# A change to a kernel

A Trainium2 kernel in Tile. Each change is traced through the code before it is run; then its result is given, and at the end why.

## The inputs

From the reference program:

~~~python
kernel_name = 'mk_seq_preln_d2_jaxref_r4_5d5b9b'
~~~

The reference program's inputs, by name, type and shape:

~~~text
L0_attn_x: float32 [8, 1024, 256]
L0_attn_Wq: float32 [256, 256]
L0_attn_bq: float32 [256]
L0_attn_Wk: float32 [256, 256]
L0_attn_bk: float32 [256]
L0_attn_Wv: float32 [256, 256]
L0_attn_bv: float32 [256]
L0_attn_Wp: float32 [256, 256]
L0_attn_bp: float32 [256]
L0_ffn_gate_w: float32 [8, 256]
L0_ffn_w_up: float32 [8, 768, 256]
L0_ffn_w_down: float32 [8, 256, 384]
L0_ffn_sg_gate: float32 [384, 256]
L0_ffn_sg_up: float32 [384, 256]
L0_ffn_sg_down: float32 [256, 384]
L1_attn_Wq: float32 [256, 256]
L1_attn_bq: float32 [256]
L1_attn_Wk: float32 [256, 256]
L1_attn_bk: float32 [256]
L1_attn_Wv: float32 [256, 256]
L1_attn_bv: float32 [256]
L1_ffn_weight: float32 [256, 256]
L1_ffn_alpha: float32 [1]
L1_ffn_bias: float32 [256]
~~~

## The kernel

This version passes the check below.

~~~python
from contextlib import ExitStack
import concourse.bass as bass
import concourse.tile as tile
from concourse import mybir
from concourse.masks import make_identity
from concourse._compat import with_exitstack
F32 = mybir.dt.float32
U32 = mybir.dt.uint32
AF = mybir.ActivationFunctionType
ALU = mybir.AluOpType
AX = mybir.AxisListType
PSUM = bass.MemoryType.PSUM
B, S, D = 8, 1024, 256
H, HD = 16, 16
NT = S // 128
NE = 8
HALF = 384
NF = HALF // 128
EPS = 1e-5
BIG = 1e30
BQ0, BK0, BQ1, BK1, ALPHA, NCOL = 0, 4, 6, 10, 12, 13
BV0, BP0, BV1, BT1 = 0, 1, 2, 3
@with_exitstack
def seq_kernel(
    ctx: ExitStack,
    tc: tile.TileContext,
    x_in: bass.AP,
    wq0: bass.AP,
    wk0: bass.AP,
    wv0: bass.AP,
    wp0: bass.AP,
    gate: bass.AP,
    w_up: bass.AP,
    w_down: bass.AP,
    wq1: bass.AP,
    wk1: bass.AP,
    wv1: bass.AP,
    wt1: bass.AP,
    cols: bass.AP,
    rows: bass.AP,
    out: bass.AP,
):
    nc = tc.nc
    const = ctx.enter_context(tc.tile_pool(name="const", bufs=1))
    work = ctx.enter_context(tc.tile_pool(name="work", bufs=1))
    small = ctx.enter_context(tc.tile_pool(name="small", bufs=2))
    ps_s = ctx.enter_context(tc.tile_pool(name="ps_s", bufs=4, space=PSUM))
    ps_t = ctx.enter_context(tc.tile_pool(name="ps_t", bufs=2, space=PSUM))
    ps_o = ctx.enter_context(tc.tile_pool(name="ps_o", bufs=2, space=PSUM))
    def psum_s():
        return ps_s.tile([128, 512], F32, tag="s", name="pss")
    def psum_t():
        return ps_t.tile([128, 512], F32, tag="t", name="pst")
    def psum_o():
        return ps_o.tile([128, 512], F32, tag="o", name="pso")
    def load_x(b):
        x = work.tile([128, NT, D], F32, tag="x", name="x", bufs=2)
        src = x_in[b].rearrange("(t p) d -> p t d", p=128)
        for i in range(4):
            nc.sync.dma_start(x[:, 2 * i : 2 * i + 2, :], src[:, 2 * i : 2 * i + 2, :])
        return x
    def resident(src, name):
        t = const.tile(list(src.shape), F32, name=name)
        nc.sync.dma_start(t, src)
        return t
    x_next = load_x(0)
    wq = [resident(wq0, "wq0_sb")]
    wk = [resident(wk0, "wk0_sb")]
    wv = [resident(wv0, "wv0_sb")]
    cols_sb = resident(cols, "cols_sb")
    rows_sb = const.tile([128, 4, D], F32, name="rows_sb")
    nc.sync.dma_start(rows_sb, rows.partition_broadcast(128))
    wp_sb = resident(wp0, "wp0_sb")
    gate_sb = resident(gate, "gate_sb")
    up_sb, down_sb = [], []
    for e in range(NE + 1):
        up_sb.append(resident(w_up[e], f"up{e}_sb"))
        down_sb.append(resident(w_down[e], f"down{e}_sb"))
    wq.append(resident(wq1, "wq1_sb"))
    wk.append(resident(wk1, "wk1_sb"))
    wv.append(resident(wv1, "wv1_sb"))
    wt_sb = resident(wt1, "wt1_sb")
    ident = const.tile([128, 128], F32, name="ident")
    make_identity(nc, ident)
    ones = const.tile([128, 128], F32, name="ones")
    nc.gpsimd.memset(ones, 1.0)
    neg_half = const.tile([128, NT], F32, name="neg_half")
    nc.gpsimd.memset(neg_half, -0.5)
    iota8 = const.tile([128, NE], F32, name="iota8")
    nc.gpsimd.iota(
        iota8, [[1, NE]], base=0, channel_multiplier=0, allow_small_or_imprecise_dtypes=True
    )
    mask0 = const.tile([128, 384], F32, name="mask0")
    nc.gpsimd.memset(mask0, 0.0)
    nc.gpsimd.affine_select(
        out=mask0[:, 0:128], in_=mask0[:, 0:128], compare_op=ALU.is_ge, fill=-BIG,
        base=0, pattern=[[1, 128]], channel_multiplier=-1,
    )
    nc.gpsimd.affine_select(
        out=mask0[:, 256:384], in_=mask0[:, 256:384], compare_op=ALU.is_ge, fill=-BIG,
        base=0, pattern=[[-1, 128]], channel_multiplier=1,
    )
    mask_mid = const.tile([128, 384], F32, name="mask_mid")
    nc.gpsimd.memset(mask_mid, 0.0)
    nc.gpsimd.memset(mask_mid[64:128, 128:192], -BIG)
    nc.gpsimd.memset(mask_mid[0:64, 320:384], -BIG)
    mask_edge = const.tile([128, 384], F32, name="mask_edge")
    nc.gpsimd.memset(mask_edge, 0.0)
    nc.gpsimd.memset(mask_edge[0:64, 128:256], -BIG)
    nc.gpsimd.memset(mask_edge[64:128, 256:384], -BIG)
    def ternary():
        part = small.tile([128, 1], F32, tag="tern", name="part")
        nc.vector.tensor_reduce(part, wt_sb, AX.XY, ALU.add, apply_absolute_value=True)
        ps = psum_o()
        nc.tensor.matmul(ps[:, 0:1], lhsT=ones, rhs=part, start=True, stop=True)
        mean = small.tile([128, 1], F32, tag="mean", name="mean")
        nc.vector.tensor_scalar(mean, ps[:, 0:1], 1.0 / (D * D), None, ALU.mult)
        delta = small.tile([128, 2], F32, tag="delta", name="delta")
        nc.vector.tensor_scalar(delta[:, 0:1], mean, 0.7, None, ALU.mult)
        nc.vector.tensor_scalar(delta[:, 1:2], mean, -0.7, None, ALU.mult)
        alpha = cols_sb[:, ALPHA : ALPHA + 1]
        for c in range(2):
            neg = small.tile([128, D], F32, tag="ao", name="neg")
            w = wt_sb[:, c, :]
            nc.vector.tensor_scalar(neg, w, delta[:, 1:2], alpha, ALU.is_lt, ALU.mult)
            nc.vector.tensor_scalar(w, w, delta[:, 0:1], alpha, ALU.is_gt, ALU.mult)
            nc.vector.tensor_tensor(w, w, neg, ALU.subtract)
    def norm_transposed(x, key_order):
        stats = small.tile([128, NT, 6], F32, tag="stats", name="stats")
        mv = small.tile([128, NT, 2], F32, tag="mv", name="mv")
        for j in range(NT):
            nc.vector.bn_stats(stats[:, j, :], x[:, j, :])
            nc.vector.bn_aggr(mv[:, j, :], stats[:, j, :])
        var = small.tile([128, NT], F32, tag="var", name="var")
        nc.vector.tensor_scalar(var, mv[:, :, 1], EPS, None, ALU.add)
        rstd = small.tile([128, NT], F32, tag="rstd", name="rstd")
        nc.gpsimd.tensor_tensor(rstd, var, neg_half, ALU.pow)
        xnT = work.tile([128, 2, S], F32, tag="xnT", name="xnT")
        for jp in range(NT // 2):
            ps = psum_t()
            pv = ps.rearrange("p (c j t) -> p c j t", c=2, j=2)
            for jj in range(2):
                j = 2 * jp + jj
                xn = small.tile([128, D], F32, tag="xn", name="xn")
                nc.vector.tensor_scalar(
                    xn, x[:, j, :], mv[:, j, 0:1], rstd[:, j : j + 1], ALU.subtract, ALU.mult
                )
                for c in range(2):
                    nc.tensor.transpose(pv[:, c, jj, :], xn[:, c * 128 : (c + 1) * 128], ident)
            pc = ps.rearrange("p (c t) -> p c t", c=2)
            if not key_order:
                pieces = [(0, 256, jp * 256)]
            elif jp == 0:
                pieces = [(0, 64, 0), (64, 256, 128)]
            elif jp == NT // 2 - 1:
                pieces = [(0, 192, 832), (192, 256, 64)]
            else:
                pieces = [(0, 256, jp * 256 + 64)]
            for lo, hi, to in pieces:
                nc.scalar.copy(xnT[:, :, to : to + hi - lo], pc[:, :, lo:hi])
        return xnT
    def qkv(xnT, layer):
        scale = 1.0 / 16.0 if layer == 0 else 0.25
        bq, bk, bv = ((BQ0, BK0, BV0), (BQ1, BK1, BV1))[layer]
        q = work.tile([128, 2, 2, S], F32, tag="q", name="q")
        k = work.tile([128, 2, S], F32, tag="k", name="k")
        v = work.tile([128, NT, H, HD + 1], F32, tag="v", name="v")
        nc.gpsimd.memset(v[:, :, :, HD : HD + 1], 1.0)
        for c in range(2):
            f = slice(c * 128, (c + 1) * 128)
            for half in range(2):
                t = slice(half * 512, (half + 1) * 512)
                for par in range(2):
                    ps = psum_s()
                    for kc in range(2):
                        nc.tensor.matmul(
                            ps, lhsT=wq[layer][:, kc, par, f], rhs=xnT[:, kc, t],
                            start=(kc == 0), stop=(kc == 1),
                        )
                    if layer == 0:
                        pieces = [(0, 512, half * 512)]
                    elif half == 0:
                        pieces = [(0, 128, 0), (128, 192, 960), (192, 512, 128)]
                    else:
                        pieces = [(0, 512, 448)]
                    i = bq + par * 2 + c
                    for lo, hi, to in pieces:
                        nc.vector.tensor_scalar(
                            q[:, par, c, to : to + hi - lo], ps[:, lo:hi],
                            cols_sb[:, i : i + 1], scale, ALU.add, ALU.mult,
                        )
                ps = psum_s()
                for kc in range(2):
                    nc.tensor.matmul(
                        ps, lhsT=wk[layer][:, kc, f], rhs=xnT[:, kc, t],
                        start=(kc == 0), stop=(kc == 1),
                    )
                nc.scalar.activation(
                    k[:, c, t], ps, AF.Identity, bias=cols_sb[:, bk + c : bk + c + 1], scale=1.0
                )
        bvv = rows_sb[:, bv, :].rearrange("p (h d) -> p h d", h=H)
        for j in range(NT):
            ps = psum_o()
            for kc in range(2):
                nc.tensor.matmul(
                    ps[:, 0:D], lhsT=xnT[:, kc, j * 128 : (j + 1) * 128], rhs=wv[layer][:, kc, :],
                    start=(kc == 0), stop=(kc == 1),
                )
            nc.vector.tensor_tensor(
                v[:, j, :, 0:HD], ps[:, 0:D].rearrange("p (h d) -> p h d", h=H), bvv, ALU.add
            )
        return q, k, v
    copies = [0]
    def spread_copy(dst, src):
        copies[0] += 1
        if copies[0] % 2:
            nc.vector.tensor_copy(dst, src)
        else:
            nc.scalar.copy(dst, src)
    def runs(tiles):
        found = []
        for n, kt in enumerate(tiles):
            if found and found[-1][1] + found[-1][2] == kt * 128:
                found[-1][2] += 128
            else:
                found.append([n * 128, kt * 128, 128])
        return found
    def scores(q, k, qt, tiles, mask, heads):
        nmax = small.tile([128, len(heads), 3], F32, tag="nmax", name="nmax", bufs=3)
        got = []
        for i, h in enumerate(heads):
            c, r, par = h // 8, (h % 8) // 2, h % 2
            rs = slice(32 * r, 32 * r + 32)
            qs = q[rs, par, c, qt * 128 : (qt + 1) * 128]
            parts = [tiles[n : n + 4] for n in range(0, len(tiles), 4)]
            pss, ps_p = [], []
            for part in parts:
                ps = psum_s()
                for at, key, n in runs(part):
                    nc.tensor.matmul(
                        ps[:, at : at + n], lhsT=qs, rhs=k[rs, c, key : key + n],
                        start=True, stop=True,
                    )
                pss.append(ps)
            if mask is not None:
                n = 128 * len(tiles)
                p = work.tile([128, 512], F32, tag="p", name="p", bufs=5)
                nc.vector.tensor_tensor_reduce(
                    out=p[:, 0:n], in0=pss[0][:, 0:n], in1=mask, scale=-1.0, scalar=3e38,
                    op0=ALU.add, op1=ALU.min, accum_out=nmax[:, i, 0:1],
                )
                nc.scalar.activation(
                    p[:, 0:n], p[:, 0:n], AF.Exp, bias=nmax[:, i, 0:1], scale=-1.0
                )
                ps_p.append(p)
            else:
                for m, ps in enumerate(pss):
                    nc.vector.tensor_reduce(
                        nmax[:, i, 1 + m : 2 + m], ps, AX.X, ALU.max, negate=True
                    )
                nc.vector.tensor_tensor(
                    nmax[:, i, 0:1], nmax[:, i, 1:2], nmax[:, i, 2:3], ALU.min
                )
                for ps in pss:
                    p = work.tile([128, 512], F32, tag="p", name="p", bufs=5)
                    nc.scalar.activation(p, ps, AF.Exp, bias=nmax[:, i, 0:1], scale=1.0)
                    ps_p.append(p)
            got.append((h, parts, ps_p))
        return got
    def weighted(po, v, got):
        for h, parts, ps_p in got:
            for m, (part, p) in enumerate(zip(parts, ps_p)):
                n = len(part)
                pt = psum_t()
                for i in range(n):
                    nc.tensor.transpose(
                        pt[:, i * 128 : (i + 1) * 128], p[:, i * 128 : (i + 1) * 128], ident
                    )
                pT = work.tile([128, 512], F32, tag="pT", name="pT", bufs=3)
                spread_copy(pT[:, 0 : n * 128], pt[:, 0 : n * 128])
                for i, kt in enumerate(part):
                    nc.tensor.matmul(
                        po[:, h, :], lhsT=pT[:, i * 128 : (i + 1) * 128], rhs=v[:, kt, h, :],
                        start=(m == 0 and i == 0),
                        stop=(m == len(parts) - 1 and i == n - 1),
                    )
    ORDER = [8 * c + 2 * r + par for c in range(2) for par in range(2) for r in range(4)]
    def attention(q, k, v, plan, finish):
        waiting = None
        outs = {}
        def drain(qt, first, last, got):
            if first:
                outs[qt] = psum_o()
            po = outs[qt][:, 0 : H * (HD + 1)].rearrange("p (h d) -> p h d", h=H)
            weighted(po, v, got)
            if last:
                rsum = small.tile([128, H, 1], F32, tag="rsum", name="rsum")
                nc.vector.reciprocal(rsum, po[:, :, HD : HD + 1])
                ao = small.tile([128, D], F32, tag="ao", name="ao")
                nc.vector.tensor_tensor(
                    ao.rearrange("p (h d) -> p h d", h=H), po[:, :, 0:HD],
                    rsum.to_broadcast([128, H, HD]), ALU.mult,
                )
                del outs[qt]
                finish(qt, ao)
        for qt, tiles, mask in plan:
            size = 4 if mask is not None else 1
            for n in range(0, H, size):
                got = scores(q, k, qt, tiles, mask, ORDER[n : n + size])
                if waiting is not None:
                    drain(*waiting)
                waiting = (qt, n == 0, n + size == H, got)
        drain(*waiting)
    def attention0(x):
        xnT = norm_transposed(x, False)
        bp = rows_sb[:, BP0, :].unsqueeze(1).to_broadcast([128, NT, D])
        nc.gpsimd.tensor_tensor(x, x, bp, ALU.add)
        q, k, v = qkv(xnT, 0)
        def finish(qt, ao):
            pt = psum_t()
            for c in range(2):
                nc.tensor.transpose(
                    pt[:, c * 128 : (c + 1) * 128], ao[:, c * 128 : (c + 1) * 128], ident
                )
            aoT = small.tile([128, D], F32, tag="aoT", name="aoT")
            nc.scalar.copy(aoT, pt[:, 0:D])
            ps = psum_o()
            for c in range(2):
                nc.tensor.matmul(
                    ps[:, 0:D], lhsT=aoT[:, c * 128 : (c + 1) * 128], rhs=wp_sb[:, c, :],
                    start=(c == 0), stop=(c == 1),
                )
            nc.vector.tensor_tensor(x[:, qt, :], ps[:, 0:D], x[:, qt, :], ALU.add)
        plan = []
        for qt in range(NT):
            lo, hi = max(0, qt - 1), min(NT, qt + 2)
            at = (lo - qt + 1) * 128
            plan.append((qt, list(range(lo, hi)), mask0[:, at : at + (hi - lo) * 128]))
        attention(q, k, v, plan, finish)
    def experts0(x):
        xnT = norm_transposed(x, False)
        pl = psum_o()
        for j in range(NT):
            for kc in range(2):
                nc.tensor.matmul(
                    pl[:, j * NE : (j + 1) * NE], lhsT=xnT[:, kc, j * 128 : (j + 1) * 128],
                    rhs=gate_sb[:, kc, :], start=(kc == 0), stop=(kc == 1),
                )
        lg = small.tile([128, NT, NE], F32, tag="lg", name="lg", bufs=1)
        nc.vector.tensor_copy(lg.rearrange("p t e -> p (t e)"), pl[:, 0 : NT * NE])
        top = small.tile([128, NT, 8], F32, tag="top", name="top", bufs=1)
        idx = small.tile([128, NT, 8], U32, tag="idx", name="idx", bufs=1)
        for j in range(NT):
            nc.vector.max(top[:, j, :], lg[:, j, :])
            nc.vector.max_index(idx[:, j, :], top[:, j, :], lg[:, j, :])
        idf = small.tile([128, NT, 2], F32, tag="idf", name="idf", bufs=1)
        nc.vector.tensor_copy(idf, idx[:, :, 0:2])
        w = small.tile([128, NT, 2], F32, tag="w", name="w", bufs=1)
        ex = small.tile([128, NT, 1], F32, tag="ex", name="ex", bufs=1)
        den = small.tile([128, NT, 1], F32, tag="den", name="den", bufs=1)
        nc.vector.tensor_tensor(ex, top[:, :, 1:2], top[:, :, 0:1], ALU.subtract)
        nc.scalar.activation(ex, ex, AF.Exp)
        nc.vector.tensor_scalar(den, ex, 1.0, 2.0, ALU.add, ALU.mult)
        nc.vector.reciprocal(w[:, :, 0:1], den)
        nc.vector.tensor_tensor(w[:, :, 1:2], w[:, :, 0:1], ex, ALU.mult)
        comb = small.tile([128, NT, NE], F32, tag="comb", name="comb", bufs=1)
        sec = small.tile([128, NT, NE], F32, tag="sec", name="sec", bufs=1)
        io = iota8.unsqueeze(1).to_broadcast([128, NT, NE])
        for n, to in ((0, comb), (1, sec)):
            nc.vector.tensor_tensor(
                to, io, idf[:, :, n : n + 1].to_broadcast([128, NT, NE]), ALU.is_equal
            )
            nc.vector.tensor_tensor(
                to, to, w[:, :, n : n + 1].to_broadcast([128, NT, NE]), ALU.mult
            )
        nc.vector.tensor_tensor(comb, comb, sec, ALU.add)
        def up(e, half):
            t = slice(half * 512, (half + 1) * 512)
            hs = []
            for fc in range(NF):
                pair = []
                for part in range(2):
                    ps = psum_s()
                    f0 = part * HALF + fc * 128
                    for kc in range(2):
                        nc.tensor.matmul(
                            ps, lhsT=up_sb[e][:, kc, f0 : f0 + 128], rhs=xnT[:, kc, t],
                            start=(kc == 0), stop=(kc == 1),
                        )
                    pair.append(ps)
                th = work.tile([128, 512], F32, tag="th", name="th", bufs=2)
                nc.scalar.activation(th, pair[0], AF.Tanh, scale=0.5)
                h = work.tile([128, 512], F32, tag="h", name="h", bufs=4)
                nc.vector.scalar_tensor_tensor(h, th, 1.0, pair[0], ALU.add, ALU.mult)
                nc.vector.tensor_tensor(h, h, pair[1], ALU.mult)
                hs.append(h)
            return hs
        def down(e, half, hs):
            for jj in range(4):
                j = half * 4 + jj
                ps = psum_o()
                for fc in range(NF):
                    nc.tensor.matmul(
                        ps[:, 0:D], lhsT=hs[fc][:, jj * 128 : (jj + 1) * 128],
                        rhs=down_sb[e][:, fc, :], start=(fc == 0), stop=(fc == NF - 1),
                    )
                by = 0.5 if e == NE else comb[:, j, e : e + 1]
                nc.vector.scalar_tensor_tensor(
                    x[:, j, :], ps[:, 0:D], by, x[:, j, :], ALU.mult, ALU.add
                )
        for e in range(NE + 1):
            for half in range(2):
                down(e, half, up(e, half))
    def attention1(x):
        xnT = norm_transposed(x, True)
        q, k, v = qkv(xnT, 1)
        def finish(qt, ao):
            if 0 < qt < NT - 1:
                nc.vector.tensor_tensor(x[:, qt, :], x[:, qt, :], ao, ALU.add)
            else:
                low, high = (0, NT - 1) if qt == 0 else (NT - 1, 0)
                for t, ps in ((low, slice(0, 64)), (high, slice(64, 128))):
                    nc.vector.tensor_tensor(x[ps, t, :], x[ps, t, :], ao[ps, :], ALU.add)
        plan = [(0, list(range(NT)), None)]
        for qt in range(1, NT - 1):
            plan.append((qt, [0, qt, qt + 1], mask_mid))
        plan.append((NT - 1, [0, 1, NT - 1], mask_edge))
        attention(q, k, v, plan, finish)
    def ternary1(x, b):
        xnT = norm_transposed(x, False)
        bt = rows_sb[:, BT1, :].unsqueeze(1).to_broadcast([128, NT, D])
        nc.gpsimd.tensor_tensor(x, x, bt, ALU.add)
        dst = out[b].rearrange("(t p) d -> p t d", p=128)
        for j in range(NT):
            ps = psum_o()
            for kc in range(2):
                nc.tensor.matmul(
                    ps[:, 0:D], lhsT=xnT[:, kc, j * 128 : (j + 1) * 128], rhs=wt_sb[:, kc, :],
                    start=(kc == 0), stop=(kc == 1),
                )
            nc.vector.tensor_tensor(x[:, j, :], ps[:, 0:D], x[:, j, :], ALU.add)
            if j % 2:
                nc.sync.dma_start(dst[:, j - 1 : j + 1, :], x[:, j - 1 : j + 1, :])
    for b in range(B):
        x = x_next
        if b + 1 < B:
            x_next = load_x(b + 1)
        attention0(x)
        if b == 0:
            ternary()
        experts0(x)
        attention1(x)
        ternary1(x, b)
def _laid_out(i):
    import numpy as np
    def kxn(w):
        return np.ascontiguousarray(w.T.reshape(w.shape[1] // 128, 128, w.shape[0]).transpose(1, 0, 2))
    odd = (np.arange(D) // HD) % 2 == 1
    def by_parity(w):
        t = kxn(w)
        a = np.zeros((128, 2, 2, D), w.dtype)
        a[:, :, 0, ~odd] = t[:, :, ~odd]
        a[:, :, 1, odd] = t[:, :, odd]
        return a
    up = np.concatenate(
        [i["L0_ffn_w_up"], np.concatenate([i["L0_ffn_sg_gate"], i["L0_ffn_sg_up"]])[None]]
    )
    down = np.concatenate([i["L0_ffn_w_down"], i["L0_ffn_sg_down"][None]])
    cols = np.zeros((NCOL, 128), np.float32)
    for at_q, at_k, bq, bk in (
        (BQ0, BK0, i["L0_attn_bq"], i["L0_attn_bk"]),
        (BQ1, BK1, i["L1_attn_bq"], i["L1_attn_bk"]),
    ):
        for par in range(2):
            row = np.zeros(D, np.float32)
            row[odd == (par == 1)] = bq[odd == (par == 1)]
            cols[at_q + 2 * par : at_q + 2 * par + 2] = row.reshape(2, 128)
        cols[at_k : at_k + 2] = bk.reshape(2, 128)
    cols[ALPHA] = np.broadcast_to(i["L1_ffn_alpha"], (128,))
    return {
        "x": np.ascontiguousarray(i["L0_attn_x"]),
        "wq0": by_parity(i["L0_attn_Wq"]),
        "wk0": kxn(i["L0_attn_Wk"]),
        "wv0": kxn(i["L0_attn_Wv"]),
        "wp0": kxn(i["L0_attn_Wp"]),
        "gate": kxn(i["L0_ffn_gate_w"]),
        "w_up": np.stack([kxn(w) for w in up]),
        "w_down": np.stack([kxn(w) for w in down]),
        "wq1": by_parity(i["L1_attn_Wq"]),
        "wk1": kxn(i["L1_attn_Wk"]),
        "wv1": kxn(i["L1_attn_Wv"]),
        "wt1": kxn(i["L1_ffn_weight"]),
        "cols": np.ascontiguousarray(cols.T),
        "rows": np.stack(
            [i["L0_attn_bv"], i["L0_attn_bp"], i["L1_attn_bv"], i["L1_ffn_bias"]]
        ),
    }
def kernel(**inputs):
    import numpy as _np
    import concourse.bacc as _bacc
    import concourse.tile as _tile
    from concourse import mybir as _mybir
    from concourse.bass_utils import run_bass_kernel_spmd as _run
    laid = _laid_out({n: _np.asarray(a) for n, a in inputs.items()})
    nc = _bacc.Bacc("TRN2", target_bir_lowering=False, num_devices=1)
    arrays, args = {}, []
    for name, a in laid.items():
        arrays[f"in_{name}_dram"] = a
        args.append(
            nc.dram_tensor(
                f"in_{name}_dram", a.shape, _mybir.dt.from_np(a.dtype), kind="ExternalInput"
            ).ap()
        )
    args.append(nc.dram_tensor("out_0_dram", (B, S, D), F32, kind="ExternalOutput").ap())
    with _tile.TileContext(nc) as tc:
        seq_kernel(tc, *args)
    r = _run(nc, [arrays], core_ids=[0])
    return r.results[0]["out_0_dram"]
~~~

## The check

Each version is built for the chip and then run in the instruction-level simulator with its race detector on. The run must end, and the outputs must be finite and agree with the reference within bounds. A version can fail by a data race, a semaphore race, a deadlock, NaN or inf, wrong values, a read of memory that it has not written, or a refusal by the build. The simulator fills memory that was never written with NaN and refuses most reads of bytes that still belong to an earlier tile. Tile gives a tile its slot at its first write; tiles of one tag take their slots in the order in which the code first writes them, while other ready work may be reordered; a deadlock over slots is found when the kernel is built.

## Change 1, to the kernel above

~~~diff
--- before.py
+++ after.py
@@ -18,7 +18,7 @@
 NF = HALF // 128
 EPS = 1e-5
 BIG = 1e30
-BQ0, BK0, BQ1, BK1, ALPHA, NCOL = 0, 4, 6, 10, 12, 13
+BQ0, BK0, BQ1, BK1, ALPHA, SQ, SK, NCOL = 0, 2, 6, 8, 12, 13, 17, 19
 BV0, BP0, BV1, BT1 = 0, 1, 2, 3
 @with_exitstack
 def seq_kernel(
@@ -44,8 +44,9 @@
     const = ctx.enter_context(tc.tile_pool(name="const", bufs=1))
     work = ctx.enter_context(tc.tile_pool(name="work", bufs=1))
     small = ctx.enter_context(tc.tile_pool(name="small", bufs=2))
-    ps_s = ctx.enter_context(tc.tile_pool(name="ps_s", bufs=4, space=PSUM))
-    ps_t = ctx.enter_context(tc.tile_pool(name="ps_t", bufs=2, space=PSUM))
+    stream = ctx.enter_context(tc.tile_pool(name="stream", bufs=3))
+    ps_s = ctx.enter_context(tc.tile_pool(name="ps_s", bufs=3, space=PSUM))
+    ps_t = ctx.enter_context(tc.tile_pool(name="ps_t", bufs=3, space=PSUM))
     ps_o = ctx.enter_context(tc.tile_pool(name="ps_o", bufs=2, space=PSUM))
     def psum_s():
         return ps_s.tile([128, 512], F32, tag="s", name="pss")
@@ -63,6 +64,12 @@
         t = const.tile(list(src.shape), F32, name=name)
         nc.sync.dma_start(t, src)
         return t
+    def expert_weights(e):
+        up = stream.tile(list(w_up[e].shape), F32, tag="up", name="up_sb")
+        nc.sync.dma_start(up, w_up[e])
+        down = stream.tile(list(w_down[e].shape), F32, tag="down", name="down_sb")
+        nc.sync.dma_start(down, w_down[e])
+        return up, down
     x_next = load_x(0)
     wq = [resident(wq0, "wq0_sb")]
     wk = [resident(wk0, "wk0_sb")]
@@ -72,10 +79,6 @@
     nc.sync.dma_start(rows_sb, rows.partition_broadcast(128))
     wp_sb = resident(wp0, "wp0_sb")
     gate_sb = resident(gate, "gate_sb")
-    up_sb, down_sb = [], []
-    for e in range(NE + 1):
-        up_sb.append(resident(w_up[e], f"up{e}_sb"))
-        down_sb.append(resident(w_down[e], f"down{e}_sb"))
     wq.append(resident(wq1, "wq1_sb"))
     wk.append(resident(wk1, "wk1_sb"))
     wv.append(resident(wv1, "wv1_sb"))
@@ -108,6 +111,12 @@
     nc.gpsimd.memset(mask_edge, 0.0)
     nc.gpsimd.memset(mask_edge[0:64, 128:256], -BIG)
     nc.gpsimd.memset(mask_edge[64:128, 256:384], -BIG)
+    maxima = {}
+    for par in range(2):
+        for n in range(2):
+            maxima[par, n] = const.tile([128, 4, 128], F32, name=f"maxima{par}{n}")
+            nc.gpsimd.memset(maxima[par, n], 0.0)
+    max_uses = [0, 0]
     def ternary():
         part = small.tile([128, 1], F32, tag="tern", name="part")
         nc.vector.tensor_reduce(part, wt_sb, AX.XY, ALU.add, apply_absolute_value=True)
@@ -160,44 +169,47 @@
                 nc.scalar.copy(xnT[:, :, to : to + hi - lo], pc[:, :, lo:hi])
         return xnT
     def qkv(xnT, layer):
-        scale = 1.0 / 16.0 if layer == 0 else 0.25
         bq, bk, bv = ((BQ0, BK0, BV0), (BQ1, BK1, BV1))[layer]
-        q = work.tile([128, 2, 2, S], F32, tag="q", name="q")
-        k = work.tile([128, 2, S], F32, tag="k", name="k")
+        q = [work.tile([128, 2, S], F32, tag=f"q{par}", name=f"q{par}_") for par in range(2)]
+        k = [work.tile([128, 2, S], F32, tag=f"k{par}", name=f"k{par}_") for par in range(2)]
         v = work.tile([128, NT, H, HD + 1], F32, tag="v", name="v")
         nc.gpsimd.memset(v[:, :, :, HD : HD + 1], 1.0)
         for c in range(2):
             f = slice(c * 128, (c + 1) * 128)
             for half in range(2):
                 t = slice(half * 512, (half + 1) * 512)
+                ps = psum_s()
+                for kc in range(2):
+                    nc.tensor.matmul(
+                        ps, lhsT=wq[layer][:, kc, f], rhs=xnT[:, kc, t],
+                        start=(kc == 0), stop=(kc == 1),
+                    )
+                if layer == 0:
+                    pieces = [(0, 512, half * 512)]
+                elif half == 0:
+                    pieces = [(0, 128, 128), (128, 192, 960), (192, 320, 0), (320, 512, 256)]
+                else:
+                    pieces = [(0, 512, 448)]
                 for par in range(2):
-                    ps = psum_s()
-                    for kc in range(2):
-                        nc.tensor.matmul(
-                            ps, lhsT=wq[layer][:, kc, par, f], rhs=xnT[:, kc, t],
-                            start=(kc == 0), stop=(kc == 1),
-                        )
-                    if layer == 0:
-                        pieces = [(0, 512, half * 512)]
-                    elif half == 0:
-                        pieces = [(0, 128, 0), (128, 192, 960), (192, 512, 128)]
-                    else:
-                        pieces = [(0, 512, 448)]
-                    i = bq + par * 2 + c
+                    s = SQ + 2 * layer + par
                     for lo, hi, to in pieces:
                         nc.vector.tensor_scalar(
-                            q[:, par, c, to : to + hi - lo], ps[:, lo:hi],
-                            cols_sb[:, i : i + 1], scale, ALU.add, ALU.mult,
+                            q[par][:, c, to : to + hi - lo], ps[:, lo:hi],
+                            cols_sb[:, bq + c : bq + c + 1], cols_sb[:, s : s + 1],
+                            ALU.add, ALU.mult,
                         )
-                ps = psum_s()
+                ps = psum_t()
                 for kc in range(2):
                     nc.tensor.matmul(
                         ps, lhsT=wk[layer][:, kc, f], rhs=xnT[:, kc, t],
                         start=(kc == 0), stop=(kc == 1),
                     )
-                nc.scalar.activation(
-                    k[:, c, t], ps, AF.Identity, bias=cols_sb[:, bk + c : bk + c + 1], scale=1.0
-                )
+                for par in range(2):
+                    i, s = bk + 2 * par + c, SK + par
+                    nc.scalar.activation(
+                        k[par][:, c, t], ps, AF.Identity,
+                        bias=cols_sb[:, i : i + 1], scale=cols_sb[:, s : s + 1],
+                    )
         bvv = rows_sb[:, bv, :].rearrange("p (h d) -> p h d", h=H)
         for j in range(NT):
             ps = psum_o()
@@ -210,117 +222,165 @@
                 v[:, j, :, 0:HD], ps[:, 0:D].rearrange("p (h d) -> p h d", h=H), bvv, ALU.add
             )
         return q, k, v
-    copies = [0]
-    def spread_copy(dst, src):
-        copies[0] += 1
-        if copies[0] % 2:
-            nc.vector.tensor_copy(dst, src)
-        else:
-            nc.scalar.copy(dst, src)
     def runs(tiles):
         found = []
-        for n, kt in enumerate(tiles):
-            if found and found[-1][1] + found[-1][2] == kt * 128:
-                found[-1][2] += 128
+        for n, t in enumerate(tiles):
+            if found and found[-1][2] == 1:
+                found[-1][2], found[-1][3] = 2, t - found[-1][1]
+            elif found and t == found[-1][1] + found[-1][2] * found[-1][3]:
+                found[-1][2] += 1
             else:
-                found.append([n * 128, kt * 128, 128])
+                found.append([n, t, 1, 1])
         return found
-    def scores(q, k, qt, tiles, mask, heads):
-        nmax = small.tile([128, len(heads), 3], F32, tag="nmax", name="nmax", bufs=3)
-        got = []
-        for i, h in enumerate(heads):
-            c, r, par = h // 8, (h % 8) // 2, h % 2
-            rs = slice(32 * r, 32 * r + 32)
-            qs = q[rs, par, c, qt * 128 : (qt + 1) * 128]
-            parts = [tiles[n : n + 4] for n in range(0, len(tiles), 4)]
-            pss, ps_p = [], []
-            for part in parts:
-                ps = psum_s()
-                for at, key, n in runs(part):
-                    nc.tensor.matmul(
-                        ps[:, at : at + n], lhsT=qs, rhs=k[rs, c, key : key + n],
-                        start=True, stop=True,
+    def columns(a, rows, c, first, n, step):
+        if n == 1 or step == 1:
+            return a[rows, c, first * 128 : (first + n) * 128]
+        return a[rows, c, :].rearrange("p (t s) -> p t s", s=128)[
+            :, first : first + (n - 1) * step + 1 : step, :
+        ]
+    def attention(q, k, v, keys_of, masks, places, bound, finish):
+        def maximum(c, par, at, place):
+            nm = maxima[par, at]
+            tiles = keys_of[place]
+            for r in range(4):
+                rs = slice(32 * r, 32 * r + 32)
+                qs = q[par][rs, c, place * 128 : (place + 1) * 128]
+                col = 32 * r + (HD if par == 0 else 0)
+                to = nm[:, place % 4, col : col + 1]
+                pss = []
+                for n in range(0, len(tiles), 4):
+                    ps = psum_s()
+                    for at_, first, many, step in runs(tiles[n : n + 4]):
+                        nc.tensor.matmul(
+                            ps[:, at_ * 128 : (at_ + many) * 128], lhsT=qs,
+                            rhs=columns(k[par], rs, c, first, many, step),
+                            start=True, stop=True,
+                        )
+                    pss.append(ps)
+                if masks[place] is not None:
+                    n = 128 * len(tiles)
+                    junk = work.tile([128, 384], F32, tag="junk", name="junk", bufs=2)
+                    nc.vector.tensor_tensor_reduce(
+                        out=junk[:, 0:n], in0=pss[0][:, 0:n], in1=masks[place], scale=-1.0,
+                        scalar=3e38, op0=ALU.add, op1=ALU.min, accum_out=to,
                     )
-                pss.append(ps)
-            if mask is not None:
-                n = 128 * len(tiles)
-                p = work.tile([128, 512], F32, tag="p", name="p", bufs=5)
-                nc.vector.tensor_tensor_reduce(
-                    out=p[:, 0:n], in0=pss[0][:, 0:n], in1=mask, scale=-1.0, scalar=3e38,
-                    op0=ALU.add, op1=ALU.min, accum_out=nmax[:, i, 0:1],
-                )
-                nc.scalar.activation(
-                    p[:, 0:n], p[:, 0:n], AF.Exp, bias=nmax[:, i, 0:1], scale=-1.0
-                )
-                ps_p.append(p)
-            else:
-                for m, ps in enumerate(pss):
-                    nc.vector.tensor_reduce(
-                        nmax[:, i, 1 + m : 2 + m], ps, AX.X, ALU.max, negate=True
-                    )
-                nc.vector.tensor_tensor(
-                    nmax[:, i, 0:1], nmax[:, i, 1:2], nmax[:, i, 2:3], ALU.min
-                )
-                for ps in pss:
-                    p = work.tile([128, 512], F32, tag="p", name="p", bufs=5)
-                    nc.scalar.activation(p, ps, AF.Exp, bias=nmax[:, i, 0:1], scale=1.0)
-                    ps_p.append(p)
-            got.append((h, parts, ps_p))
-        return got
-    def weighted(po, v, got):
-        for h, parts, ps_p in got:
-            for m, (part, p) in enumerate(zip(parts, ps_p)):
-                n = len(part)
-                pt = psum_t()
-                for i in range(n):
-                    nc.tensor.transpose(
-                        pt[:, i * 128 : (i + 1) * 128], p[:, i * 128 : (i + 1) * 128], ident
-                    )
-                pT = work.tile([128, 512], F32, tag="pT", name="pT", bufs=3)
-                spread_copy(pT[:, 0 : n * 128], pt[:, 0 : n * 128])
-                for i, kt in enumerate(part):
-                    nc.tensor.matmul(
-                        po[:, h, :], lhsT=pT[:, i * 128 : (i + 1) * 128], rhs=v[:, kt, h, :],
-                        start=(m == 0 and i == 0),
-                        stop=(m == len(parts) - 1 and i == n - 1),
-                    )
-    ORDER = [8 * c + 2 * r + par for c in range(2) for par in range(2) for r in range(4)]
-    def attention(q, k, v, plan, finish):
-        waiting = None
-        outs = {}
-        def drain(qt, first, last, got):
-            if first:
-                outs[qt] = psum_o()
-            po = outs[qt][:, 0 : H * (HD + 1)].rearrange("p (h d) -> p h d", h=H)
-            weighted(po, v, got)
-            if last:
-                rsum = small.tile([128, H, 1], F32, tag="rsum", name="rsum")
-                nc.vector.reciprocal(rsum, po[:, :, HD : HD + 1])
-                ao = small.tile([128, D], F32, tag="ao", name="ao")
-                nc.vector.tensor_tensor(
-                    ao.rearrange("p (h d) -> p h d", h=H), po[:, :, 0:HD],
-                    rsum.to_broadcast([128, H, HD]), ALU.mult,
-                )
-                del outs[qt]
-                finish(qt, ao)
-        for qt, tiles, mask in plan:
-            size = 4 if mask is not None else 1
-            for n in range(0, H, size):
-                got = scores(q, k, qt, tiles, mask, ORDER[n : n + size])
-                if waiting is not None:
-                    drain(*waiting)
-                waiting = (qt, n == 0, n + size == H, got)
-        drain(*waiting)
+                else:
+                    two = small.tile([128, 2], F32, tag="two", name="two", bufs=3)
+                    for m, ps in enumerate(pss):
+                        nc.vector.tensor_reduce(
+                            two[:, m : m + 1], ps, AX.X, ALU.max, negate=True
+                        )
+                    nc.vector.tensor_tensor(to, two[:, 0:1], two[:, 1:2], ALU.min)
+        def into_q(c, par, at, half):
+            pt = psum_s()
+            for i in range(4):
+                nc.tensor.transpose(pt[:, i * 128 : (i + 1) * 128], maxima[par, at][:, i, :], ident)
+            to = q[par][:, c, half * 512 : (half + 1) * 512]
+            nc.vector.tensor_tensor(to, pt, to, ALU.add)
+        def maxima_of(g):
+            c, par = g // 2, g % 2
+            for half in range(2):
+                at = max_uses[par] % 2
+                max_uses[par] += 1
+                for i in range(4):
+                    maximum(c, par, at, half * 4 + i)
+                    yield
+                into_q(c, par, at, half)
+        def weights(c, par, kt, at):
+            n = 128 * len(at)
+            w = work.tile([128, 4, 512], F32, tag="w", name="w", bufs=3)
+            for r in range(4):
+                rs = slice(32 * r, 32 * r + 32)
+                ps = psum_t()
+                (_, first, many, step), = runs(at)
+                nc.tensor.matmul(
+                    ps[:, 0:n], lhsT=k[par][rs, c, kt * 128 : (kt + 1) * 128],
+                    rhs=columns(q[par], rs, c, first, many, step), start=True, stop=True,
+                )
+                nc.scalar.activation(w[:, r, 0:n], ps[:, 0:n], AF.Exp)
+            bound(w, kt, at)
+            return w
+        def sums(po, c, par, half, kt, at, w, first, last):
+            n = 128 * len(at)
+            (_, place, many, step), = runs(at)
+            place -= 4 * half
+            for r in range(4):
+                rs = slice(32 * r, 32 * r + HD + 1)
+                if many == 1 or step == 1:
+                    to = po[rs, place * 128 : (place + many) * 128]
+                else:
+                    to = po[rs, :].rearrange("p (t s) -> p t s", s=128)[
+                        :, place : place + (many - 1) * step + 1 : step, :
+                    ]
+                nc.tensor.matmul(
+                    to, lhsT=v[:, kt, 8 * c + 2 * r + par, :], rhs=w[:, r, 0:n],
+                    start=first, stop=last, skip_group_check=True,
+                )
+        def attended(g):
+            c, par = g // 2, g % 2
+            waiting = []
+            def step():
+                po, half, kt, at, w, first, last = waiting.pop(0)
+                sums(po, c, par, half, kt, at, w, first, last)
+                if last:
+                    oT = work.tile([128, 512], F32, tag="oT", name="oT", bufs=2)
+                    nc.scalar.copy(oT, po)
+                    pt = psum_o()
+                    for i in range(4):
+                        nc.tensor.transpose(
+                            pt[:, i * 128 : (i + 1) * 128], oT[:, i * 128 : (i + 1) * 128], ident
+                        )
+                    finish(g, half, pt.rearrange("p (t r d) -> p t r d", t=4, r=4))
+            for half in range(2):
+                po = psum_o()
+                todo = places[half]
+                for n, (kt, at) in enumerate(todo):
+                    w = weights(c, par, kt, at)
+                    waiting.append((po, half, kt, at, w, n == 0, n == len(todo) - 1))
+                    if len(waiting) > 1:
+                        step()
+                    yield
+            while waiting:
+                step()
+                yield
+        for _ in maxima_of(0):
+            pass
+        for g in range(4):
+            nxt = maxima_of(g + 1) if g < 3 else iter(())
+            n = sum(map(len, places))
+            done = 0
+            for i, _ in enumerate(attended(g)):
+                while done < 8 * (i + 1) / n:
+                    next(nxt, None)
+                    done += 1
+            for _ in nxt:
+                pass
+    def normalized(pt, to):
+        rsum = small.tile([128, 4, 4, 1], F32, tag="rsum", name="rsum")
+        nc.vector.reciprocal(rsum, pt[:, :, :, HD : HD + 1])
+        nc.vector.tensor_tensor(
+            to, pt[:, :, :, 0:HD], rsum.to_broadcast([128, 4, 4, HD]), ALU.mult
+        )
     def attention0(x):
         xnT = norm_transposed(x, False)
         bp = rows_sb[:, BP0, :].unsqueeze(1).to_broadcast([128, NT, D])
         nc.gpsimd.tensor_tensor(x, x, bp, ALU.add)
         q, k, v = qkv(xnT, 0)
-        def finish(qt, ao):
-            pt = psum_t()
+        ao = work.tile([128, NT, D], F32, tag="xnT", name="ao")
+        def bound(w, kt, at):
+            for n, qt in enumerate(at):
+                if qt != kt:
+                    sign = 1 if qt < kt else -1
+                    part = w[:, :, n * 128 : (n + 1) * 128]
+                    nc.gpsimd.affine_select(
+                        out=part, in_=part, compare_op=ALU.is_ge, fill=0.0, base=0,
+                        pattern=[[0, 4], [sign, 128]], channel_multiplier=-sign,
+                    )
+        def projected(qt):
+            pt = psum_o()
             for c in range(2):
                 nc.tensor.transpose(
-                    pt[:, c * 128 : (c + 1) * 128], ao[:, c * 128 : (c + 1) * 128], ident
+                    pt[:, c * 128 : (c + 1) * 128], ao[:, qt, c * 128 : (c + 1) * 128], ident
                 )
             aoT = small.tile([128, D], F32, tag="aoT", name="aoT")
             nc.scalar.copy(aoT, pt[:, 0:D])
@@ -331,12 +391,25 @@
                     start=(c == 0), stop=(c == 1),
                 )
             nc.vector.tensor_tensor(x[:, qt, :], ps[:, 0:D], x[:, qt, :], ALU.add)
-        plan = []
+        def finish(g, half, pt):
+            c, par = g // 2, g % 2
+            heads = ao.rearrange("p t (c r e d) -> p t c r e d", c=2, r=4, e=2)
+            normalized(pt, heads[:, half * 4 : half * 4 + 4, c, :, par, :])
+            if g == 3:
+                for i in range(4):
+                    projected(half * 4 + i)
+        keys_of, masks = [], []
         for qt in range(NT):
             lo, hi = max(0, qt - 1), min(NT, qt + 2)
             at = (lo - qt + 1) * 128
-            plan.append((qt, list(range(lo, hi)), mask0[:, at : at + (hi - lo) * 128]))
-        attention(q, k, v, plan, finish)
+            keys_of.append(list(range(lo, hi)))
+            masks.append(mask0[:, at : at + (hi - lo) * 128])
+        places = []
+        for half in range(2):
+            mine = range(half * 4, half * 4 + 4)
+            near = [(kt, [qt for qt in mine if abs(qt - kt) < 2]) for kt in range(NT)]
+            places.append([(kt, at) for kt, at in near if at])
+        attention(q, k, v, keys_of, masks, places, bound, finish)
     def experts0(x):
         xnT = norm_transposed(x, False)
         pl = psum_o()
@@ -374,17 +447,17 @@
                 to, to, w[:, :, n : n + 1].to_broadcast([128, NT, NE]), ALU.mult
             )
         nc.vector.tensor_tensor(comb, comb, sec, ALU.add)
-        def up(e, half):
+        def up(up_sb, half):
             t = slice(half * 512, (half + 1) * 512)
             hs = []
             for fc in range(NF):
                 pair = []
                 for part in range(2):
-                    ps = psum_s()
+                    ps = (psum_s, psum_t)[part]()
                     f0 = part * HALF + fc * 128
                     for kc in range(2):
                         nc.tensor.matmul(
-                            ps, lhsT=up_sb[e][:, kc, f0 : f0 + 128], rhs=xnT[:, kc, t],
+                            ps, lhsT=up_sb[:, kc, f0 : f0 + 128], rhs=xnT[:, kc, t],
                             start=(kc == 0), stop=(kc == 1),
                         )
                     pair.append(ps)
@@ -395,37 +468,77 @@
                 nc.vector.tensor_tensor(h, h, pair[1], ALU.mult)
                 hs.append(h)
             return hs
-        def down(e, half, hs):
+        def down(e, down_sb, half, hs):
             for jj in range(4):
                 j = half * 4 + jj
                 ps = psum_o()
                 for fc in range(NF):
                     nc.tensor.matmul(
                         ps[:, 0:D], lhsT=hs[fc][:, jj * 128 : (jj + 1) * 128],
-                        rhs=down_sb[e][:, fc, :], start=(fc == 0), stop=(fc == NF - 1),
+                        rhs=down_sb[:, fc, :], start=(fc == 0), stop=(fc == NF - 1),
                     )
                 by = 0.5 if e == NE else comb[:, j, e : e + 1]
                 nc.vector.scalar_tensor_tensor(
                     x[:, j, :], ps[:, 0:D], by, x[:, j, :], ALU.mult, ALU.add
                 )
         for e in range(NE + 1):
+            up_sb, down_sb = expert_weights(e)
             for half in range(2):
-                down(e, half, up(e, half))
+                down(e, down_sb, half, up(up_sb, half))
     def attention1(x):
         xnT = norm_transposed(x, True)
         q, k, v = qkv(xnT, 1)
-        def finish(qt, ao):
-            if 0 < qt < NT - 1:
-                nc.vector.tensor_tensor(x[:, qt, :], x[:, qt, :], ao, ALU.add)
+        tile_at = [1, 0, 2, 3, 4, 5, 6, 7]
+        def bound(w, kt, at):
+            for n, place in enumerate(at):
+                qt, lo = tile_at[place], n * 128
+                if kt == 0 or qt == 0:
+                    continue
+                if qt == NT - 1:
+                    lo += 0 if kt == 1 else 64
+                    part = w[:, :, lo : lo + 64]
+                elif qt == kt:
+                    part = w[0:64, :, lo + 64 : lo + 128]
+                else:
+                    part = w[64:128, :, lo : lo + 64]
+                nc.gpsimd.memset(part, 0.0)
+        def finish(g, half, pt):
+            c, par = g // 2, g % 2
+            ao = small.tile([128, 4, 4, HD], F32, tag="ao4", name="ao4")
+            normalized(pt, ao)
+            heads = x.rearrange("p t (c r e d) -> p t c r e d", c=2, r=4, e=2)[:, :, c, :, par, :]
+            def add(ps, t, place):
+                n = t.stop - t.start
+                to = heads[ps, t]
+                nc.gpsimd.tensor_tensor(to, to, ao[ps, place : place + n], ALU.add)
+            every = slice(0, 128)
+            low, high = slice(0, 64), slice(64, 128)
+            if half == 0:
+                add(every, slice(1, 2), 0)
+                add(low, slice(0, 1), 1)
+                add(high, slice(7, 8), 1)
+                add(every, slice(2, 4), 2)
             else:
-                low, high = (0, NT - 1) if qt == 0 else (NT - 1, 0)
-                for t, ps in ((low, slice(0, 64)), (high, slice(64, 128))):
-                    nc.vector.tensor_tensor(x[ps, t, :], x[ps, t, :], ao[ps, :], ALU.add)
-        plan = [(0, list(range(NT)), None)]
-        for qt in range(1, NT - 1):
-            plan.append((qt, [0, qt, qt + 1], mask_mid))
-        plan.append((NT - 1, [0, 1, NT - 1], mask_edge))
-        attention(q, k, v, plan, finish)
+                add(every, slice(4, 7), 0)
+                add(low, slice(7, 8), 3)
+                add(high, slice(0, 1), 3)
+        keys_of, masks = [], []
+        for qt in tile_at:
+            if qt == 0:
+                keys_of.append(list(range(NT)))
+                masks.append(None)
+            elif qt < NT - 1:
+                keys_of.append([0, qt, qt + 1])
+                masks.append(mask_mid)
+            else:
+                keys_of.append([0, 1, NT - 1])
+                masks.append(mask_edge)
+        places = []
+        for half in range(2):
+            mine = range(half * 4, half * 4 + 4)
+            met = [(kt, [p for p in mine if kt in keys_of[p]]) for kt in range(NT)]
+            places.append([(kt, at) for kt, at in met if at])
+        attention(q, k, v, keys_of, masks, places, bound, finish)
     def ternary1(x, b):
         xnT = norm_transposed(x, False)
         bt = rows_sb[:, BT1, :].unsqueeze(1).to_broadcast([128, NT, D])
@@ -456,37 +569,37 @@
     def kxn(w):
         return np.ascontiguousarray(w.T.reshape(w.shape[1] // 128, 128, w.shape[0]).transpose(1, 0, 2))
     odd = (np.arange(D) // HD) % 2 == 1
-    def by_parity(w):
-        t = kxn(w)
-        a = np.zeros((128, 2, 2, D), w.dtype)
-        a[:, :, 0, ~odd] = t[:, :, ~odd]
-        a[:, :, 1, odd] = t[:, :, odd]
-        return a
     up = np.concatenate(
         [i["L0_ffn_w_up"], np.concatenate([i["L0_ffn_sg_gate"], i["L0_ffn_sg_up"]])[None]]
     )
     down = np.concatenate([i["L0_ffn_w_down"], i["L0_ffn_sg_down"][None]])
     cols = np.zeros((NCOL, 128), np.float32)
+    own = [~odd[:128], odd[:128]]
+    first = np.arange(128) % HD == 0
     for at_q, at_k, bq, bk in (
         (BQ0, BK0, i["L0_attn_bq"], i["L0_attn_bk"]),
         (BQ1, BK1, i["L1_attn_bq"], i["L1_attn_bk"]),
     ):
+        cols[at_q : at_q + 2] = bq.reshape(2, 128)
         for par in range(2):
-            row = np.zeros(D, np.float32)
-            row[odd == (par == 1)] = bq[odd == (par == 1)]
-            cols[at_q + 2 * par : at_q + 2 * par + 2] = row.reshape(2, 128)
-        cols[at_k : at_k + 2] = bk.reshape(2, 128)
+            for c in range(2):
+                row = np.where(own[par], bk.reshape(2, 128)[c], 0.0)
+                cols[at_k + 2 * par + c] = np.where(first & ~own[par], 1.0, row)
+    for par in range(2):
+        cols[SQ + par] = np.where(own[par], 1.0 / 16.0, 0.0)
+        cols[SQ + 2 + par] = np.where(own[par], 0.25, 0.0)
+        cols[SK + par] = np.where(own[par], 1.0, 0.0)
     cols[ALPHA] = np.broadcast_to(i["L1_ffn_alpha"], (128,))
     return {
         "x": np.ascontiguousarray(i["L0_attn_x"]),
-        "wq0": by_parity(i["L0_attn_Wq"]),
+        "wq0": kxn(i["L0_attn_Wq"]),
         "wk0": kxn(i["L0_attn_Wk"]),
         "wv0": kxn(i["L0_attn_Wv"]),
         "wp0": kxn(i["L0_attn_Wp"]),
         "gate": kxn(i["L0_ffn_gate_w"]),
         "w_up": np.stack([kxn(w) for w in up]),
         "w_down": np.stack([kxn(w) for w in down]),
-        "wq1": by_parity(i["L1_attn_Wq"]),
+        "wq1": kxn(i["L1_attn_Wq"]),
         "wk1": kxn(i["L1_attn_Wk"]),
         "wv1": kxn(i["L1_attn_Wv"]),
         "wt1": kxn(i["L1_ffn_weight"]),
~~~

### Trace

1. The diff in its order.
   - Constants: `BQ0..NCOL` are renumbered to 19 columns, with `SQ` and `SK` new.
   - Pools: `stream` (bufs=3) is added; `ps_s` goes 4 to 3, `ps_t` 2 to 3, `ps_o` stays 2.
   - `expert_weights` streams the tags `up` and `down`; the resident copies go.
   - `maxima`: four const tiles `[128, 4, 128]`, zeroed by GpSimd.
   - `qkv`: q and k become pairs, one per parity; scale and bias come from `cols_sb`; k uses `psum_t`.
   - `runs` and `columns`: stepped runs of tiles.
   - `attention`: key-major scores, tags `w` (3), `junk` (2), `oT` (2), `two` (3), and `po` in `psum_o`.
   - `normalized` and `attention0`: `ao` under tag `xnT`, `affine_select` on w, `projected`.
   - Experts: PSUM tags split, streamed weights.
   - `attention1`: `tile_at`, memsets on w, `finish` on GpSimd.
   - `_laid_out`: plain q weights and masked columns.

2. Column indices. Does each read column have a writer? q bias is at 0–1 and 6–7; k bias at `at_k + 2 * par + c` is 2–5 and 8–11; alpha is 12; `SQ` is 13–16; `SK` is 17–18. That makes 19 columns, none doubled. The first trip of k reads `i = 2`, `s = 17`; the last reads `i = 8+2+1 = 11`, `s = 18`. All agree.

3. Space. PSUM is 3+3+2 = 8 banks of 2 KiB, which is exactly the count per partition. In SBUF the residents give back 9 × (6144 + 3072) = 82944 bytes, and `stream` takes 27648. Mainly new are maxima 8192, w 3 × 8192 = 24576, junk 3072, oT 4096, `ao4` 2048 and the extra k 8192; p (10240), pT (6144) and 4096 of q weights go. The sum shrinks, so no space fault arises.

4. The maxima trick. For `par == 0` the own heads are rows 0–15 of each quadrant, and `col = 32 * r + HD` is row 16. k holds `np.where(first & ~own[par], 1.0, row)`, which is 1.0 at row 16. q there is `(ps + b) * 0`, so 0 before `into_q` and the negated maximum after it. `maximum` runs before `into_q` for its half, and `maxima_of(g + 1)` touches another (c, par). For `par == 1` the column is row 0 of the quadrant, again a foreign row. Columns written in `maxima[par, at]` are the same at each use; the rest stay at the memset's 0. The score becomes s − max, as the softmax needs.

5. Are q places filled in layer 1? Pieces for half 0 go to 128–255, 960–1023, 0–127 and 256–447; half 1 goes to 448–959. Every column has one writer. Tokens 64–191 are place 1's wrap (tile 0) by `tile_at`: columns 0–127 of `xnT` carry tile 0 and land at 128, which is place 1. This holds.

6. One-run unpacking `(_, first, many, step), = runs(at)`. Layer 1, half 0 has key lists [0,1,2], all, [0,2,3], [0,3,4]. kt=0 gives [0,1,2,3]; kt=1 [0,1]; kt=2 [0,1,2]; kt=3 [1,2,3]; kt=4 [1,3], one run of step 2; kt=5 to 7 [1]. Half 1: kt=0 gives all four, kt=1 [7], kt=4 [4], kt=5 [4,5], kt=6 [5,6], kt=7 [6,7]. Each is one run. Layer 0 has only contiguous lists. A key run such as [0,2,3] splits into (0,2 with step 2) and (3). Whether the builder takes a three-dimensional rhs against a flat output of the same count is not shown by the printed lines.

7. Accumulation flags in `sums`. Layer 0, half 0: kt=0 with `start=True` writes columns 0–255, and kt=1 with `start=False` writes 0–383. Does it add onto stale data at 256–383? The Trainium skill's PSUM page says a first matmul clears the bits over the whole bank in each quadrant written, so those columns are overwritten. Every r starts its own quadrant 32r with `first`. Columns 384–511 are first met at kt=2 the same way. Column coverage of `po` is complete in both halves.

8. Partition coverage of `po`. The output is `rs = slice(32 * r, 32 * r + HD + 1)`, so rows 0–16, 32–48, 64–80 and 96–112. The stationary operand `v[:, kt, 8 * c + 2 * r + par, :]` has HD+1 = 17 columns, since v is `[128, NT, H, HD + 1]`, so exactly 17 output partitions are written. Who writes rows 17–31, 49–63, 81–95 and 113–127? No memset of `po` exists, and `po = psum_o()` only names a tile. The PSUM page agrees that inactive partitions of a written quadrant keep their old data even though their bit is set.

9. Who reads them? On the last key tile of a half: `nc.scalar.copy(oT, po)`. It takes all 128 partitions and 512 columns, including 60 rows which this tile never wrote. Before it, in `qkv`, both `ps_o` slots carried `ps[:, 0:D]` tiles over 128 partitions, so in columns 0–255 those rows still belong to an earlier tile. Columns 256–511 of these slots have had no writer at all at b=0: the v projections stop at D = 256. The read is therefore illegal on both counts. `finish` using only d = 0–16 later does not help, as the copy itself and the transposes of `oT[:, i * 128 : (i + 1) * 128]` come earlier.

10. Could something else fail before this point? Slots of `ps_o`: half 1's `po` is named before half 0's `pt`, but its first write lies in `sums` after half 0's `step()` has copied and finished; two slots suffice. `psum_s` needs at most two at once for `pss`, with three slots. w has at most two waiting plus one. `ao` under tag `xnT` is first written in `finish`, after `qkv` has read the old tile. No cycle appears. GpSimd touches only SBUF.

11. Remaining places. `bound` in layer 0 keeps key ≤ query + 128-type bands: for `qt < kt` the sign is 1, matching `mask0[:, 256:384]` with rows and columns exchanged. In layer 1 `qt == kt` zeroes keys 0–63 for queries 64–127, which fits `mask_mid[64:128, 128:192]`; `qt + 1` zeroes keys 64–127 for queries 0–63, which fits `mask_mid[0:64, 320:384]`. For tile 7, kt=1 zeroes queries 0–63 and kt=7 queries 64–127, as `mask_edge` does. Streamed expert weights have three slots and are ordered by the tile dependencies.

12. Weighing. The arithmetic, slots and flags hold; one unproven item is the shape check for stepped runs. The certain fault on every schedule is `nc.scalar.copy(oT, po)` over rows which `sums` never wrote, met in the first group of layer 0 at b=0. The forecast is a refused read of unwritten or earlier-tile PSUM bytes, with NaN on the way as the less likely label.

Verdict before the run: it reads memory that it has not written, or goes out of bounds (chance of passing: 6 in 100).

### Result

The version read memory that it had not written, or went out of bounds.

~~~text
RuntimeError: Attempt to read data for psum tensor pso_426 (id: 55) accessed memory that's potentially conflicting with
  - pso_277 (line 56, id: 19)
~~~

## Trying a fix

Steps 8 and 9 found this. By the printed tile order, pso_426 (id: 55) is likely the first `po`, and pso_277 (id: 19), named through `psum_o`'s line 56, a v projection's tile. A repair can copy only the rows of `sums` and still give the transposes a fully written `oT`.

~~~diff
--- before.py
+++ after.py
@@ -325,5 +325,8 @@
                 if last:
                     oT = work.tile([128, 512], F32, tag="oT", name="oT", bufs=2)
-                    nc.scalar.copy(oT, po)
+                    nc.gpsimd.memset(oT, 0.0)
+                    for r in range(4):
+                        rs = slice(32 * r, 32 * r + HD + 1)
+                        nc.scalar.copy(oT[rs, :], po[rs, :])
                     pt = psum_o()
                     for i in range(4):
~~~

The four copies read rows 32r to 32r+16, all 512 columns, which `sums` has written. The memset makes the other 60 rows of `oT` zero, so the transposes meet neither old bytes nor NaN. No tile, bank or byte of space is added, and each copy starts on a quadrant. What remains is what the first fault hid: the stepped runs, the mixed start flags within a bank, and the values of layer 1. The start flags and the values traced clean, and the one unproven item is the shape check for stepped runs, so a pass is likely. Chance of passing: 83 in 100.

The patched version passed the check.

The pass confirms that quadrant copies into a zeroed `oT` cure the fault in the build and simulator; the patched version was not run on a chip. Every copy now reads only written rows, and the whole change is kept. It gives up the single copy of `po` for a memset and four copies on each half. The role of `pso_277` was inferred from tile order.

## Why change 1 failed

The deciding rule is the check's: it refuses most reads of bytes that still belong to an earlier tile, this copy included, whether or not later code discards them. Before the change, `pT` supplied 128 output partitions, and only written columns of `po` were read.

On a chip (not run), the PSUM page says the inactive partitions keep their old data. `normalized` discards those columns, so finite stale values likely do no harm. Columns 256–511 may hold an earlier kernel's bytes, and whether a NaN there would spread through the transpose is not settled.

The trace in hindsight. Steps 8 and 9 decided it.

Step 5 is false at "Tokens 64–191 are place 1's wrap": place 1 holds tokens 0–63 and 960–1023, while tokens 64–127 go from `xnT` column 128 to q column 960.

Step 10 overcounts at "w has at most two waiting plus one", though three slots are still enough: `if len(waiting) > 1` runs `step()`, so at most two w tiles are pending in total, the new one included.

Step 6 left open whether a stepped operand passes against a flat one. The patched version leaves `columns` and `runs` as they were, so its pass settles this for the build and simulator. It also leaves the accumulation flags of step 7 and the `po` slot order of step 10 unchanged.

To carry over. When matmul outputs are packed into partition quadrants of one PSUM tile, compare the partitions each matmul writes (the column count of `lhsT`) with those that the evacuating copy reads. Discarding the extra rows later does not make the check allow the read.
